# A change to a kernel

A Trainium2 kernel in raw Bass. Each change is traced through the code before it is run; then its result is given, and at the end why.

## The kernel

This version passes the check below. Parts that the changes do not touch are left out, as marked.

~~~python
from contextlib import ExitStack
import concourse.bass as bass
from concourse import mybir
ALU = mybir.AluOpType
ACT = mybir.ActivationFunctionType
F32 = mybir.dt.float32
AX_X = mybir.AxisListType.X
P = 128
EPS = 1e-5
SLOPE = 0.01
TAPS = [(dy, dx) for dy in (-1, 0, 1) for dx in (-1, 0, 1)]
PE_TAPS = [[4, 1, 7], [4, 1, 7]]
DVE_TAPS = [[t for t in range(9) if t not in PE_TAPS[o]] for o in range(2)]
def conv_preact_kernel(nc, x, w1t, b1, w2t, b2, a1t, a2t, rw, rb, out):
    B, C, H, W = x.shape
    HALVES = C // P
    HID = a1t.shape[1]
    GROUP = C // 32
    ROWS = 8
    CP = ROWS * W
    K = H // ROWS
    BANK = 512
    BROWS = BANK // W
    NPIX = H * W
    PITCH = W + 2
    NT = [len(DVE_TAPS[o]) for o in range(HALVES)]
# ... lines 27 to 29 left out
    x1_dram = nc.dram_tensor("x1_dram", [B, C, NPIX], F32, kind="Internal").ap()
    x1v = x1_dram.rearrange("b (o p) n -> p (b o) n", p=P)
    with ExitStack() as ctx:
        def sb(name, shape):
            return ctx.enter_context(nc.sbuf_tensor(name, shape, F32))
        def sem(name):
            return ctx.enter_context(nc.semaphore(name))
        body = sb("body", [P, HALVES, H + 2, PITCH])
# ... lines 38 to 40 left out
        unused = ctx.enter_context(nc.sbuf_tensor("unused", [P, 4, CP], mybir.dt.bfloat16))
# ... lines 42 to 47 left out
        taps = sb("taps", [P, HALVES, 9])
        vecs = sb("vecs", [P, 3, HALVES])
        b1c, b2c, rbc = (vecs[:, i, :] for i in range(3))
        ident = sb("ident", [P, P])
        group = sb("group", [P, P])
        diag = sb("diag", [P, HALVES, max(map(len, PE_TAPS)), P])
        minus_half = sb("minus_half", [P, 4])
        tap_sum = sb("tap_sum", [P, HALVES])
# ... lines 56 to 58 left out
        total = sb("total", [P, 8])
        u_part = sb("u_part", [P, 4, K + 2])
# ... lines 61 to 65 left out
        beta2 = sb("beta2", [P, HALVES])
# ... lines 67 to 71 left out
        var = sb("var", [P, 4])
        mean = sb("mean", [P, 4])
        gmean = sb("gmean", [P, 4])
        dev = sb("dev", [P, 4])
        tmp4 = sb("tmp4", [P, 4])
        grstd = sb("grstd", [P, 4])
        xs_ = sb("xs_", [P, HALVES])
        xr = sb("xr", [P, HALVES])
        pooled = sb("pooled", [P, HALVES])
# ... lines 81 to 83 left out
        alpha = sb("alpha", [P, HALVES])
        padk = sb("padk", [P, HALVES])
        u_neg_pivot = sb("u_neg_pivot", [P, HALVES])
        k_rows = sb("k_rows", [P, HALVES, 2])
        k_cols = sb("k_cols", [P, HALVES, 2])
        k_corner = sb("k_corner", [P, HALVES, 2, 2])
        uv = sb("uv", [P, 8, HALVES])
        u_scale = sb("u_scale", [P, HALVES])
        u_shift = sb("u_shift", [P, HALVES])
        relu_scale = sb("relu_scale", [P, HALVES])
        relu_shift = sb("relu_shift", [P, HALVES])
        slope_scale = sb("slope_scale", [P, HALVES])
        out_shift = sb("out_shift", [P, HALVES])
        ps_conv = ctx.enter_context(nc.psum_tensor("ps_conv", [P, HALVES, CP], F32))
        ps_dw = ctx.enter_context(nc.psum_tensor("ps_dw", [P, HALVES, CP], F32))
        ps_gm, ps_gq = ps_conv[:, 0, 0:4], ps_conv[:, 0, 4:8]
        ps_b1, ps_at = ps_conv[:, 0, 8:10], ps_conv[:, 0, 10:12]
        ps_hid = ps_conv[0:HID, 0, 12:13]
        ps_b2 = ps_dw[:, 1, 0:2]
        const_loaded = sem("const_loaded")
        const_pool = sem("const_pool")
# ... lines 105 to 113 left out
        x1_half = sem("x1_half")
        x1_squared = sem("x1_squared")
        dw_products = sem("dw_products")
        tap_added = sem("tap_added")
        u_written = sem("u_written")
        u_summed = sem("u_summed")
# ... lines 120 to 127 left out
        x_chain = sem("x_chain")
        a_chain = sem("a_chain")
        u_chain = sem("u_chain")
        edge_summed = sem("edge_summed")
        H_STEPS = ["top", "aggr0", "aggr1", "ve", "rstd", "w0", "w1", "prod", "neg", "beta"]
        G_STEPS = ["total", "dm", "dm2", "var", "var0", "mean", "prod", "gmean", "dev", "dev2",
                   "q", "prod2", "ve", "rstd"]
        X_STEPS = ["t", "t2", "te", "rstd", "s", "w0", "w1", "prod", "bias", "pivots", "upivot"]
        A_STEPS = ["pool", "hid", "copy", "leaky", "att", "sigmoid", "alpha", "k", "krows", "kcols",
                   "kcorner"]
        U_STEPS = ["rows", "cols", "corner", "total", "m", "m2", "var", "var0", "mean", "t", "t2",
                   "te", "rstd", "scale", "kw", "akw", "c0", "am", "mu", "d", "shift", "scale99",
                   "shift99", "scale01", "last"]
        CONST_CLEARED = 4
        CONST_DVE = CONST_CLEARED + sum(map(len, PE_TAPS)) + 3
        def after(steps, n, name):
            return n * len(steps) + steps.index(name) + 1
        def rows(o, first, count, c0=1, cn=W):
            return body[:, o, bass.ds(first, count), c0:c0 + cn]
        def grid(ap):
            return ap.rearrange("p (r w) -> p r w", w=W)
        block = ctx.enter_context(nc.Block())
# ... lines 150 to 255 left out
        def _(pe):
# ... lines 257 to 277 left out
            def conv2_weights(b):
                pe.wait_ge(h_chain, after(H_STEPS, b, "w1"))
                for o in range(HALVES):
                    for i in range(HALVES):
                        mm = pe.matmul(ps_b2[:, o:o + 1], w2_s[:, i, o * P:(o + 1) * P],
                                       h_mv[:, i, 0:1], start=i == 0, stop=i == HALVES - 1)
                mm.then_inc(h_chain, 1)
            def conv2_chunk(b, j, q, first=False):
                k = 2 * j + q
                if not first:
                    pe.wait_ge(x1_half, b * 2 * K + 2 * k)
                for o in range(HALVES):
                    for n in range(2):
                        for i in range(HALVES):
                            mm = pe.matmul(ps_conv[:, o, n * BANK:(n + 1) * BANK],
                                           w2_s[:, i, o * P:(o + 1) * P],
                                           rows(i, k * ROWS + 1 + n * BROWS, BROWS),
                                           start=i == 0, stop=i == HALVES - 1)
                mm.then_inc(conv2_done, 1)
            def dw_chunk(b, k, edge=None):
                pe.wait_ge(x1_half, b * 2 * K + 2 * (k + (1 if edge == "last" else 2)))
                for o in range(HALVES):
                    if edge != "first":
                        pe.wait_ge(u_written, b * 2 * K + 2 * k + o - 1)
                    for n in range(2):
                        for m, t in enumerate(PE_TAPS[o]):
                            dy, dx = TAPS[t]
                            mm = pe.matmul(ps_dw[:, o, n * BANK:(n + 1) * BANK], diag[:, o, m],
                                           rows(o, k * ROWS + 1 + dy + n * BROWS, BROWS, 1 + dx),
                                           start=m == 0, stop=m == len(PE_TAPS[o]) - 1)
                    mm.then_inc(dw_products, 1)
            def group_product(n, dst, src, before):
                pe.wait_ge(g_chain, after(G_STEPS, n, before))
                pe.matmul(dst, group[:], src, start=True, stop=True).then_inc(g_chain, 1)
            def x_bias(n):
                pe.wait_ge(x_chain, after(X_STEPS, n, "w1"))
                for o in range(HALVES):
                    for i in range(HALVES):
                        mm = pe.matmul(ps_b1[:, o:o + 1], w1_s[:, i, o * P:(o + 1) * P],
                                       mean[:, i:i + 1], start=i == 0, stop=i == HALVES - 1)
                mm.then_inc(x_chain, 1)
            def attention(b):
                pe.wait_ge(a_chain, after(A_STEPS, b, "pool"))
                for i in range(HALVES):
                    mm = pe.matmul(ps_hid, att1[:, i, :], pooled[:, i:i + 1],
                                   start=i == 0, stop=i == HALVES - 1)
                mm.then_inc(a_chain, 1)
                pe.wait_ge(a_chain, after(A_STEPS, b, "leaky"))
                for o in range(HALVES):
                    mm = pe.matmul(ps_at[:, o:o + 1], att2[:, o * P:(o + 1) * P], hidden[:],
                                   start=True, stop=True)
                mm.then_inc(a_chain, 1)
            def conv2_phase(b, last):
                conv2_weights(b)
                conv2_chunk(b, 0, 0, first=True)
                conv2_chunk(b, 0, 1)
                conv2_chunk(b, 1, 0)
                dw_chunk(b, 0, "first")
                conv2_chunk(b, 1, 1)
                dw_chunk(b, 1)
                with pe.Fori(2, K // 2) as j:
                    for q in range(2):
                        conv2_chunk(b, j, q)
                        dw_chunk(b, 2 * j + q - 2)
                dw_chunk(b, K - 2)
                group_product(b + 1, ps_gm, mean[:], "mean")
                group_product(b + 1, ps_gq, tmp4[:], "q")
                dw_chunk(b, K - 1, "last")
                if not last:
                    x_bias(b + 1)
                attention(b)
            pe.wait_ge(const_pool, 6)
            pe.wait_ge(const_loaded, 16 * 8)
            pe.wait_ge(const_dve, CONST_DVE)
            group_product(0, ps_gm, mean[:], "mean")
            group_product(0, ps_gq, tmp4[:], "q")
# ... lines 354 to 360 left out
        def _(act):
# ... lines 362 to 366 left out
            def store_out(b, k, q, o):
                act.wait_ge(out_ready, b * 2 * K + 2 * k + o + 1)
                act.dma_start(ov[:, bass.ds(b * HALVES + o, 1), bass.ds(k * CP, CP)],
                              fin_ring[:, q, o:o + 1]).then_inc(out_stored[2 * q + o], 16)
# ... lines 371 to 385 left out
            def after_x(b, k, o):
                act.wait_ge(x_summed, b * 2 * K + 2 * k + o + 1)
            def after_u(b, k, o):
                act.wait_ge(u_summed, b * 2 * K + 2 * k + o + 1)
            def after_x1(b, k, o):
                act.wait_ge(x1_squared, b * 2 * K + 2 * k + o + 1)
            def x1_squares(b, k, freed):
                for o in range(HALVES):
                    act.wait_ge(x1_half, b * 2 * K + 2 * k + o + 1)
                    if freed is not None:
                        freed(o)
                    nc.scalar.activation(grid(unused[:, o]), rows(o, k * ROWS + 1, ROWS), ACT.Square,
                                         bias=neg_pivot[:, 2 + o:3 + o],
                                         accum_out=part[:, 6 + o, bass.ds(k, 1)]).then_inc(x1_squared, 1)
            def u_sums(b, k, freed, skip_top=0, skip_bottom=0):
                n = ROWS - skip_top - skip_bottom
                for o in range(HALVES):
                    act.wait_ge(u_written, b * 2 * K + 2 * k + o + 1)
                    freed(o)
                    src = rows(o, k * ROWS + skip_top, n, 2, W - 2)
                    for m, func in enumerate((ACT.Identity, ACT.Square)):
                        dst = unused[:, 2 * (1 - o) + m]
                        made = nc.scalar.activation(grid(dst)[:, 0:n, 0:W - 2], src, func,
                                                    bias=u_neg_pivot[:, o:o + 1],
                                                    accum_out=u_part[:, 2 * m + o, bass.ds(k, 1)])
                    made.then_inc(u_summed, 1)
            def conv2_phase(b, last):
                def u_freed(k):
                    def freed(o):
                        if o == 1:
                            after_x1(b, k + 3, 1)
                        elif not last:
                            after_x(b + 1, k + 2, 1)
                        elif not isinstance(k, int):
                            after_u(b, k - 1, 0)
                    return freed
                def x_sums_next(j, q, freed):
                    if not last:
                        x_sums(b + 1, j, q, freed)
# ... lines 425 to 446 left out
                        x_sums_next(j, q, lambda o: after_u(b, k - 3, 0))
                u_sums(b, K - 3, lambda o: after_x(b + 1, K - 1, 1) if o == 0 and not last
                       else after_u(b, K - 4, o))
                act.wait_ge(a_chain, after(A_STEPS, b, "att"))
                nc.scalar.activation(attn[:], ps_at, ACT.Sigmoid).then_inc(a_chain, 1)
                u_sums(b, K - 2, lambda o: after_u(b, K - 3, o))
                u_sums(b, K - 1, lambda o: after_u(b, K - 2, o), skip_bottom=1)
                act.wait_ge(u_chain, after(U_STEPS, b, "corner"))
                for o in range(HALVES):
                    top_bottom = body[:, o, 0:H:H - 1, 1:W + 1]
                    left_right = body[:, o, 1:H - 1, 1:W + 1:W - 1]
                    for n, (src, r, w) in enumerate(((top_bottom, 2, W), (left_right, H - 2, 2))):
                        for m, func in enumerate((ACT.Identity, ACT.Square)):
                            dst = unused[:, 2 * n + m, o * 2 * W:o * 2 * W + r * w]
                            made = nc.scalar.activation(dst.rearrange("p (r w) -> p r w", w=w), src, func,
                                                        bias=u_neg_pivot[:, o:o + 1],
                                                        accum_out=u_part[:, 2 * m + o, K + n:K + n + 1])
                made.then_inc(edge_summed, 1)
            def relu_u(b, k, o):
                nc.scalar.activation(grid(ps_dw[:, o]), rows(o, k * ROWS, ROWS), ACT.Relu,
                                     bias=relu_shift[:, o:o + 1], scale=relu_scale[:, o:o + 1]
                                     ).then_inc(relu_done, 1)
            def write_h(b, k, o):
                act.wait_ge(conv1_done, b * 2 * K + 2 * k + o + 1)
                nc.scalar.activation(rows(o, k * ROWS + 1, ROWS), grid(ps_conv[:, o]), ACT.Relu,
                                     bias=bias1[:, o:o + 1]).then_inc(h_written, 1)
            def final_phase(b, conv1):
                def h_over_u(k):
                    for o in range(HALVES):
                        act.wait_ge(leaky_done, b * 2 * K + 2 * min_chunk(k) + o + 1)
                        write_h(b + 1, k, o)
                def min_chunk(k):
                    return k if isinstance(k, int) and k == K - 1 else k + 1
                def chunk(k, q):
                    for o in range(HALVES):
                        act.wait_ge(out_ready, b * 2 * K + 2 * k + o + 1)
                        relu_u(b, k + 1, o)
                    for o in range(HALVES):
                        store_out(b, k, q, o)
                    if conv1:
                        h_over_u(k)
                act.wait_ge(u_chain, after(U_STEPS, b, "last"))
                for o in range(HALVES):
                    relu_u(b, 0, o)
                with act.Fori(0, K // 2 - 1) as j:
# ... lines 492 to 496 left out
                for o in range(HALVES):
                    store_out(b, K - 1, 1, o)
            act.wait_ge(const_dve, CONST_CLEARED)
            for q in range(2):
                load_stat(0, q, q)
# ... lines 502 to 519 left out
        def _(dve):
            V = nc.vector
            def step(chain, steps, n, name, make):
                at = steps.index(name)
                if not (at == 0):
                    dve.wait_ge(chain, n * len(steps) + at)
                make().then_inc(chain, 1)
            def g_steps_to_mean(n):
                s = lambda name, make: step(g_chain, G_STEPS, n, name, make)
                s("total", lambda: V.reduce_sum(total[:], part[:], AX_X))
                s("dm", lambda: V.scalar_tensor_tensor(out=dm[:], in0=total[:, 0:4], scalar=1.0 / NPIX,
                                                       in1=neg_pivot[:], op0=ALU.mult, op1=ALU.add))
                s("dm2", lambda: V.tensor_tensor(tmp4[:], dm[:], dm[:], ALU.mult))
                s("var", lambda: V.scalar_tensor_tensor(out=var[:], in0=total[:, 4:8], scalar=1.0 / NPIX,
                                                        in1=tmp4[:], op0=ALU.mult, op1=ALU.subtract))
                s("var0", lambda: V.tensor_scalar(var[:], var[:], 0.0, None, ALU.max))
                s("mean", lambda: V.scalar_tensor_tensor(out=mean[:], in0=total[:, 0:4],
                                                         scalar=1.0 / NPIX, in1=add_back[:],
                                                         op0=ALU.mult, op1=ALU.add))
            def g_steps_to_q(n):
                s = lambda name, make: step(g_chain, G_STEPS, n, name, make)
                s("gmean", lambda: V.tensor_copy(gmean[:], ps_gm))
                s("dev", lambda: V.tensor_tensor(dev[:], mean[:], gmean[:], ALU.subtract))
                s("dev2", lambda: V.tensor_tensor(tmp4[:], dev[:], dev[:], ALU.mult))
                s("q", lambda: V.tensor_tensor(tmp4[:], tmp4[:], var[:], ALU.add))
            def g_steps_to_ve(n):
                step(g_chain, G_STEPS, n, "ve", lambda: V.tensor_scalar(tmp4[:], ps_gq, EPS, None, ALU.add))
            def x_steps_to_weights(n):
                s = lambda name, make: step(x_chain, X_STEPS, n, name, make)
                dve.wait_ge(g_chain, after(G_STEPS, n, "rstd"))
                s("t", lambda: V.tensor_tensor(xs_[:], var[:, 0:2], grstd[:, 0:2], ALU.mult))
                s("t2", lambda: V.tensor_tensor(xs_[:], xs_[:], grstd[:, 0:2], ALU.mult))
                s("te", lambda: V.tensor_scalar(xs_[:], xs_[:], EPS, None, ALU.add))
                dve.wait_ge(x_chain, after(X_STEPS, n, "rstd"))
                V.tensor_tensor(xs_[:], xr[:], grstd[:, 0:2], ALU.mult).then_inc(x_chain, 1)
                for i in range(HALVES):
                    s(f"w{i}", lambda i=i: V.tensor_scalar(w1_s[:, i, :], w1_raw[:, i, :],
                                                           xs_[:, i:i + 1], None, ALU.mult))
            def x_steps_to_end(n):
                s = lambda name, make: step(x_chain, X_STEPS, n, name, make)
                s("bias", lambda: V.tensor_tensor(bias1[:], b1c, ps_b1, ALU.subtract))
                s("pivots", lambda: V.tensor_scalar(neg_pivot[:, 2:4], mean[:, 0:2], -1.0, None, ALU.mult))
                s("upivot", lambda: V.tensor_tensor(u_neg_pivot[:], neg_pivot[:, 2:4], tap_sum[:], ALU.mult))
            def h_steps(b):
                s = lambda name, make: step(h_chain, H_STEPS, b, name, make)
                dve.wait_ge(h_counted, (b + 1) * 2 * K)
                s("top", lambda: V.memset(body[:, :, 0, :], 0.0))
                for i in range(HALVES):
                    V.bn_aggr(h_mv[:, i, :], h_stats[:, i].rearrange("p a b -> p (a b)")
                              ).then_inc(h_chain, 1)
                s("ve", lambda: V.tensor_scalar(h_ve[:], h_mv[:, :, 1], EPS, None, ALU.add))
                for i in range(HALVES):
                    s(f"w{i}", lambda i=i: V.tensor_scalar(w2_s[:, i, :], w2_raw[:, i, :],
                                                           h_rstd[:, i:i + 1], None, ALU.mult))
                s("neg", lambda: V.tensor_tensor(neg_beta2[:], ps_b2, b2c, ALU.subtract))
                s("beta", lambda: V.tensor_scalar(beta2[:], neg_beta2[:], -1.0, None, ALU.mult))
                dve.wait_ge(h_chain, after(H_STEPS, b, "beta"))
                V.tensor_copy(add_back[:, 2:4], beta2[:])
            def write_x1(b, j, q):
                k = 2 * j + q
                dve.wait_ge(conv2_done, b * K + k + 1)
                dve.wait_ge(x_loaded[q], 16 * (b * K + K // 2 + j + 1))
                for o in range(HALVES):
                    V.scalar_tensor_tensor(out=rows(o, k * ROWS + 1, ROWS), in0=grid(ps_conv[:, o]),
                                           scalar=neg_beta2[:, o:o + 1], in1=grid(x_ring[:, q, o]),
                                           op0=ALU.max, op1=ALU.add,
                                           accum_out=part[:, 2 + o, bass.ds(k, 1)]).then_inc(x1_half, 1)
            def write_u(b, k, j, q):
                taps_per_chunk = NT[0] + NT[1] - 2
                dve.wait_ge(dw_products, b * 2 * K + 2 * k + 2)
                dve.wait_ge(x1_squared, b * 2 * K + 2 * k + 2)
                dve.wait_ge(spilled[q], 32 * (b * (K // 2) + j + 1))
                done = 0
                for m in range(max(NT)):
                    for o in range(HALVES):
                        if m >= NT[o]:
                            continue
                        t = DVE_TAPS[o][m]
                        dy, dx = TAPS[t]
                        src = rows(o, k * ROWS + 1 + dy, ROWS, 1 + dx)
                        final = m == NT[o] - 1
                        if m > 0:
                            dve.wait_ge(tap_added, (b * K + k) * taps_per_chunk + done_at[o])
                        ins = V.scalar_tensor_tensor(
                            out=rows(o, k * ROWS, ROWS) if final else grid(ps_dw[:, o]),
                            in0=src, scalar=taps[:, o, t:t + 1], in1=grid(ps_dw[:, o]),
                            op0=ALU.mult, op1=ALU.add)
                        if final:
                            ins.then_inc(u_written, 1)
                        else:
                            ins.then_inc(tap_added, 1)
                            done += 1
                            done_at[o] = done
            done_at = [0, 0]
            def a_steps(b):
                s = lambda name, make: step(a_chain, A_STEPS, b, name, make)
                s("pool", lambda: V.tensor_tensor(pooled[:], dev[:, 2:4], grstd[:, 2:4], ALU.mult))
                s("copy", lambda: V.tensor_copy(hidden_raw[:], ps_hid))
                s("leaky", lambda: V.scalar_tensor_tensor(out=hidden[:], in0=hidden_raw[:], scalar=SLOPE,
                                                          in1=hidden_raw[:], op0=ALU.mult, op1=ALU.max))
            def a_steps_to_end(b):
                s = lambda name, make: step(a_chain, A_STEPS, b, name, make)
                s("alpha", lambda: V.tensor_tensor(alpha[:], attn[:], grstd[:, 2:4], ALU.mult))
                s("k", lambda: V.tensor_tensor(padk[:], gmean[:, 2:4], beta2[:], ALU.subtract))
                wide = padk[:].unsqueeze(2).to_broadcast([P, HALVES, 2])
                s("krows", lambda: V.tensor_tensor(k_rows[:], edge_rows[:], wide, ALU.mult))
                s("kcols", lambda: V.tensor_tensor(k_cols[:], edge_cols[:], wide, ALU.mult))
                corners = taps[:].rearrange("p o (y x) -> p o y x", x=3)[:, :, 0:3:2, 0:3:2]
                s("kcorner", lambda: V.tensor_tensor(
                    k_corner[:], corners,
                    padk[:].unsqueeze(2).unsqueeze(3).to_broadcast([P, HALVES, 2, 2]), ALU.mult))
            def u_steps(b):
                s = lambda name, make: step(u_chain, U_STEPS, b, name, make)
                dve.wait_ge(a_chain, after(A_STEPS, b, "kcorner"))
                dve.wait_ge(u_summed, (b + 1) * 2 * K)
                tb = body[:, :, 0:H:H - 1, 1:W + 1]
                s("rows", lambda: V.tensor_tensor(tb, tb, k_rows[:].unsqueeze(3).to_broadcast([P, 2, 2, W]), ALU.add))
                lr = body[:, :, 0:H, 1:W + 1:W - 1]
                s("cols", lambda: V.tensor_tensor(lr, lr, k_cols[:].unsqueeze(2).to_broadcast([P, 2, H, 2]), ALU.add))
                cc = body[:, :, 0:H:H - 1, 1:W + 1:W - 1]
                s("corner", lambda: V.tensor_tensor(cc, cc, k_corner[:], ALU.subtract))
                dve.wait_ge(edge_summed, b + 1)
                v = lambda i: uv[:, i, :]
                s("total", lambda: V.reduce_sum(u_total[:], u_part[:], AX_X))
                s("m", lambda: V.tensor_scalar(v(0), u_total[:, 0:2], 1.0 / NPIX, None, ALU.mult))
                s("m2", lambda: V.tensor_tensor(v(1), v(0), v(0), ALU.mult))
                s("var", lambda: V.scalar_tensor_tensor(out=v(1), in0=u_total[:, 2:4], scalar=1.0 / NPIX,
                                                        in1=v(1), op0=ALU.mult, op1=ALU.subtract))
                s("var0", lambda: V.tensor_scalar(v(1), v(1), 0.0, None, ALU.max))
                s("mean", lambda: V.tensor_tensor(v(0), v(0), u_neg_pivot[:], ALU.subtract))
                s("t", lambda: V.tensor_tensor(v(3), v(1), alpha[:], ALU.mult))
                s("t2", lambda: V.tensor_tensor(v(3), v(3), alpha[:], ALU.mult))
                s("te", lambda: V.tensor_scalar(v(3), v(3), EPS, None, ALU.add))
                s("scale", lambda: V.tensor_tensor(u_scale[:], alpha[:], v(4), ALU.mult))
                s("kw", lambda: V.tensor_tensor(v(5), padk[:], tap_sum[:], ALU.mult))
                s("akw", lambda: V.tensor_tensor(v(5), v(5), alpha[:], ALU.mult))
                s("c0", lambda: V.tensor_tensor(v(5), rbc, v(5), ALU.subtract))
                s("am", lambda: V.tensor_tensor(v(6), alpha[:], v(0), ALU.mult))
                s("mu", lambda: V.tensor_tensor(v(6), v(6), v(5), ALU.add))
                s("d", lambda: V.tensor_tensor(v(7), v(5), v(6), ALU.subtract))
                s("shift", lambda: V.tensor_tensor(u_shift[:], v(7), v(4), ALU.mult))
                s("scale99", lambda: V.tensor_scalar(relu_scale[:], u_scale[:], 1.0 - SLOPE, None, ALU.mult))
                s("shift99", lambda: V.tensor_scalar(relu_shift[:], u_shift[:], 1.0 - SLOPE, None, ALU.mult))
                s("scale01", lambda: V.tensor_scalar(slope_scale[:], u_scale[:], SLOPE, None, ALU.mult))
                s("last", lambda: V.scalar_tensor_tensor(out=out_shift[:], in0=u_shift[:], scalar=SLOPE,
                                                         in1=beta2[:], op0=ALU.mult, op1=ALU.add))
            def conv2_phase(b, last):
                write_x1(b, 0, 0)
                write_x1(b, 0, 1)
                write_x1(b, 1, 0)
                write_u(b, 0, 0, 0)
                write_x1(b, 1, 1)
                write_u(b, 1, 0, 1)
                with dve.Fori(2, K // 2) as j:
                    for q in range(2):
                        write_x1(b, j, q)
                        write_u(b, 2 * j + q - 2, j - 1, q)
                dve.wait_ge(x1_squared, (b + 1) * 2 * K)
                dve.wait_ge(x_summed, (b + 2) * 2 * K if not last else B * 2 * K)
                g_steps_to_mean(b + 1)
                write_u(b, K - 2, K // 2 - 1, 0)
                g_steps_to_q(b + 1)
                g_steps_to_ve(b + 1)
                write_u(b, K - 1, K // 2 - 1, 1)
                dve.wait_ge(g_chain, after(G_STEPS, b + 1, "rstd"))
                if not last:
                    x_steps_to_weights(b + 1)
                a_steps(b)
                a_steps_to_end(b)
                u_steps(b)
                if not last:
                    x_steps_to_end(b + 1)
            def make_out(b, j, q):
                at = b * 2 * K + 4 * j + 2 * q
                for o in range(HALVES):
                    dve.wait_ge(relu_done, at + o + 1)
                    V.scalar_tensor_tensor(out=grid(ps_dw[:, o]), in0=rows(o, (2 * j + q) * ROWS, ROWS),
                                           scalar=slope_scale[:, o:o + 1], in1=grid(ps_dw[:, o]),
                                           op0=ALU.mult, op1=ALU.add).then_inc(leaky_done, 1)
                for o in range(HALVES):
                    dve.wait_ge(fin_loaded[2 * q + o], 16 * (b * (K // 2) + j + 1))
                    dve.wait_ge(leaky_done, at + o + 1)
                    V.scalar_tensor_tensor(out=fin_ring[:, q, o], in0=ps_dw[:, o],
                                           scalar=out_shift[:, o:o + 1], in1=fin_ring[:, q, o],
                                           op0=ALU.add, op1=ALU.add).then_inc(out_ready, 1)
            def count_h(b, j, q):
                for o in range(HALVES):
                    dve.wait_ge(h_written, b * 2 * K + 4 * j + 2 * q + o + 1)
                    for n in range(2):
                        k2 = 4 * j + 2 * q + n
                        ins = V.bn_stats(h_stats[:, o, bass.ds(k2, 1), :].rearrange("p a b -> p (a b)"),
                                         rows(o, 2 * (2 * j + q) * BROWS + 1 + n * BROWS, BROWS))
                    ins.then_inc(h_counted, 1)
# ... lines 713 to 724 left out
            V.reduce_sum(edge_cols[:], taps[:].rearrange("p o (y x) -> p o x y", x=3)[:, :, 0:3:2, :],
                         AX_X).then_inc(const_dve, 1)
            V.reduce_sum(tap_sum[:], taps[:], AX_X).then_inc(const_dve, 1)
            dve.wait_ge(const_dve, CONST_DVE)
            dve.wait_ge(x_summed, 2 * K)
            g_steps_to_mean(0)
            g_steps_to_q(0)
            g_steps_to_ve(0)
            x_steps_to_weights(0)
            x_steps_to_end(0)
            with dve.Fori(0, K // 2) as j:
                for q in range(2):
                    count_h(0, j, q)
# ... lines 738 to 753 left out
def kernel(**inputs):
# ... lines 755 to 757 left out
    C = inputs["x"].shape[1]
# ... lines 759 to 771 left out
    aps = [nc.dram_tensor(f"in_{n}", a.shape, mybir.dt.from_np(a.dtype), kind="ExternalInput").ap()
           for n, a in arrays.items()]
    out = nc.dram_tensor("out_0", inputs["x"].shape, F32, kind="ExternalOutput").ap()
# ... lines 775 to 778 left out
~~~

## The check

Each version is built for the chip and then run in the instruction-level simulator with its race detector on. The run must end, and the outputs must be finite and agree with the reference within bounds. A version can fail by a data race, a semaphore race, a deadlock, NaN or inf, wrong values, a read of memory that it has not written, or a refusal by the build. The simulator fills memory that was never written with NaN and refuses most reads of bytes that still belong to an earlier tile. The race detector takes semaphore waits and drains, with what follows from them, as order. Queue order serves between TensorE's matmuls and transposes, except in the row-tile case below; on another engine it does not order a compute instruction's write after an earlier compute instruction's read, whatever the distance. It also counts as data races, when nothing orders them, two engines on one PSUM bank and 32-partition quadrant, reads included; two matmuls from different row tiles of one tiling mode into one bank and quadrant; and two Pool instructions in which different Q7 cores both read or both write the same 16 partitions, the cores being counted from each operand's start partition. A wait on an engine's compute instruction covers its earlier compute instructions. Most reads of SBUF or PSUM bytes last written under another tensor's name are refused, padding included.

## Change 1, to the kernel above

~~~diff
--- before.py
+++ after.py
@@ -88,8 +88,6 @@
         k_cols = sb("k_cols", [P, HALVES, 2])
         k_corner = sb("k_corner", [P, HALVES, 2, 2])
         uv = sb("uv", [P, 8, HALVES])
-        u_scale = sb("u_scale", [P, HALVES])
-        u_shift = sb("u_shift", [P, HALVES])
         relu_scale = sb("relu_scale", [P, HALVES])
         relu_shift = sb("relu_shift", [P, HALVES])
         slope_scale = sb("slope_scale", [P, HALVES])
@@ -129,15 +127,17 @@
         a_chain = sem("a_chain")
         u_chain = sem("u_chain")
         edge_summed = sem("edge_summed")
+        m_chain = sem("m_chain")
         H_STEPS = ["top", "aggr0", "aggr1", "ve", "rstd", "w0", "w1", "prod", "neg", "beta"]
         G_STEPS = ["total", "dm", "dm2", "var", "var0", "mean", "prod", "gmean", "dev", "dev2",
                    "q", "prod2", "ve", "rstd"]
         X_STEPS = ["t", "t2", "te", "rstd", "s", "w0", "w1", "prod", "bias", "pivots", "upivot"]
         A_STEPS = ["pool", "hid", "copy", "leaky", "att", "sigmoid", "alpha", "k", "krows", "kcols",
-                   "kcorner"]
-        U_STEPS = ["rows", "cols", "corner", "total", "m", "m2", "var", "var0", "mean", "t", "t2",
-                   "te", "rstd", "scale", "kw", "akw", "c0", "am", "mu", "d", "shift", "scale99",
-                   "shift99", "scale01", "last"]
+                   "kcorner", "kw", "akw", "c0"]
+        U_STEPS = ["top", "cols", "corner", "bottom0", "cols0", "corner0", "bottom1", "cols1",
+                   "corner1", "total", "m", "m2", "var", "vt", "vt2", "te", "rstd", "rscale", "rshift",
+                   "sscale", "oshift", "last"]
+        M_STEPS = ["mean", "am", "mu", "d"]
         CONST_CLEARED = 4
         CONST_DVE = CONST_CLEARED + sum(map(len, PE_TAPS)) + 3
         def after(steps, n, name):
@@ -294,18 +294,20 @@
                                            rows(i, k * ROWS + 1 + n * BROWS, BROWS),
                                            start=i == 0, stop=i == HALVES - 1)
                 mm.then_inc(conv2_done, 1)
+            def dw_half(b, k, o, edge=None):
+                pe.wait_ge(x1_half, b * 2 * K + 2 * (k + (1 if edge == "last" else 2)))
+                if edge != "first":
+                    pe.wait_ge(u_written, b * 2 * K + 2 * k + o - 1)
+                for n in range(2):
+                    for m, t in enumerate(PE_TAPS[o]):
+                        dy, dx = TAPS[t]
+                        mm = pe.matmul(ps_dw[:, o, n * BANK:(n + 1) * BANK], diag[:, o, m],
+                                       rows(o, k * ROWS + 1 + dy + n * BROWS, BROWS, 1 + dx),
+                                       start=m == 0, stop=m == len(PE_TAPS[o]) - 1)
+                mm.then_inc(dw_products, 1)
             def dw_chunk(b, k, edge=None):
-                pe.wait_ge(x1_half, b * 2 * K + 2 * (k + (1 if edge == "last" else 2)))
-                for o in range(HALVES):
-                    if edge != "first":
-                        pe.wait_ge(u_written, b * 2 * K + 2 * k + o - 1)
-                    for n in range(2):
-                        for m, t in enumerate(PE_TAPS[o]):
-                            dy, dx = TAPS[t]
-                            mm = pe.matmul(ps_dw[:, o, n * BANK:(n + 1) * BANK], diag[:, o, m],
-                                           rows(o, k * ROWS + 1 + dy + n * BROWS, BROWS, 1 + dx),
-                                           start=m == 0, stop=m == len(PE_TAPS[o]) - 1)
-                    mm.then_inc(dw_products, 1)
+                for o in range(HALVES):
+                    dw_half(b, k, o, edge)
             def group_product(n, dst, src, before):
                 pe.wait_ge(g_chain, after(G_STEPS, n, before))
                 pe.matmul(dst, group[:], src, start=True, stop=True).then_inc(g_chain, 1)
@@ -316,12 +318,13 @@
                         mm = pe.matmul(ps_b1[:, o:o + 1], w1_s[:, i, o * P:(o + 1) * P],
                                        mean[:, i:i + 1], start=i == 0, stop=i == HALVES - 1)
                 mm.then_inc(x_chain, 1)
-            def attention(b):
+            def attention_hidden(b):
                 pe.wait_ge(a_chain, after(A_STEPS, b, "pool"))
                 for i in range(HALVES):
                     mm = pe.matmul(ps_hid, att1[:, i, :], pooled[:, i:i + 1],
                                    start=i == 0, stop=i == HALVES - 1)
                 mm.then_inc(a_chain, 1)
+            def attention_out(b):
                 pe.wait_ge(a_chain, after(A_STEPS, b, "leaky"))
                 for o in range(HALVES):
                     mm = pe.matmul(ps_at[:, o:o + 1], att2[:, o * P:(o + 1) * P], hidden[:],
@@ -339,13 +342,16 @@
                     for q in range(2):
                         conv2_chunk(b, j, q)
                         dw_chunk(b, 2 * j + q - 2)
-                dw_chunk(b, K - 2)
+                dw_half(b, K - 2, 0)
                 group_product(b + 1, ps_gm, mean[:], "mean")
                 group_product(b + 1, ps_gq, tmp4[:], "q")
-                dw_chunk(b, K - 1, "last")
+                dw_half(b, K - 2, 1)
                 if not last:
                     x_bias(b + 1)
-                attention(b)
+                attention_hidden(b)
+                dw_half(b, K - 1, 0, "last")
+                attention_out(b)
+                dw_half(b, K - 1, 1, "last")
             pe.wait_ge(const_pool, 6)
             pe.wait_ge(const_loaded, 16 * 8)
             pe.wait_ge(const_dve, CONST_DVE)
@@ -397,8 +403,8 @@
                     nc.scalar.activation(grid(unused[:, o]), rows(o, k * ROWS + 1, ROWS), ACT.Square,
                                          bias=neg_pivot[:, 2 + o:3 + o],
                                          accum_out=part[:, 6 + o, bass.ds(k, 1)]).then_inc(x1_squared, 1)
-            def u_sums(b, k, freed, skip_top=0, skip_bottom=0):
-                n = ROWS - skip_top - skip_bottom
+            def u_sums(b, k, freed, skip_top=0):
+                n = ROWS - skip_top
                 for o in range(HALVES):
                     act.wait_ge(u_written, b * 2 * K + 2 * k + o + 1)
                     freed(o)
@@ -447,21 +453,29 @@
                         x_sums_next(j, q, lambda o: after_u(b, k - 3, 0))
                 u_sums(b, K - 3, lambda o: after_x(b + 1, K - 1, 1) if o == 0 and not last
                        else after_u(b, K - 4, o))
+                u_sums(b, K - 2, lambda o: after_u(b, K - 3, o))
                 act.wait_ge(a_chain, after(A_STEPS, b, "att"))
                 nc.scalar.activation(attn[:], ps_at, ACT.Sigmoid).then_inc(a_chain, 1)
-                u_sums(b, K - 2, lambda o: after_u(b, K - 3, o))
-                u_sums(b, K - 1, lambda o: after_u(b, K - 2, o), skip_bottom=1)
                 act.wait_ge(u_chain, after(U_STEPS, b, "corner"))
-                for o in range(HALVES):
-                    top_bottom = body[:, o, 0:H:H - 1, 1:W + 1]
-                    left_right = body[:, o, 1:H - 1, 1:W + 1:W - 1]
-                    for n, (src, r, w) in enumerate(((top_bottom, 2, W), (left_right, H - 2, 2))):
+                after_u(b, K - 2, 1)
+                for o in range(HALVES):
+                    top = rows(o, 0, 1)
+                    left_right = body[:, o, 1:H - ROWS, 1:W + 1:W - 1]
+                    for n, (src, r, w) in enumerate(((top, 1, W), (left_right, H - ROWS - 1, 2))):
                         for m, func in enumerate((ACT.Identity, ACT.Square)):
                             dst = unused[:, 2 * n + m, o * 2 * W:o * 2 * W + r * w]
                             made = nc.scalar.activation(dst.rearrange("p (r w) -> p r w", w=w), src, func,
                                                         bias=u_neg_pivot[:, o:o + 1],
                                                         accum_out=u_part[:, 2 * m + o, K + n:K + n + 1])
                 made.then_inc(edge_summed, 1)
+                act.wait_ge(edge_summed, b + 1)
+                for o in range(HALVES):
+                    act.wait_ge(u_chain, after(U_STEPS, b, f"corner{o}"))
+                    for m, func in enumerate((ACT.Identity, ACT.Square)):
+                        made = nc.scalar.activation(grid(unused[:, 2 * o + m]), rows(o, H - ROWS, ROWS),
+                                                    func, bias=u_neg_pivot[:, o:o + 1],
+                                                    accum_out=u_part[:, 2 * m + o, K - 1:K])
+                    made.then_inc(u_summed, 1)
             def relu_u(b, k, o):
                 nc.scalar.activation(grid(ps_dw[:, o]), rows(o, k * ROWS, ROWS), ACT.Relu,
                                      bias=relu_shift[:, o:o + 1], scale=relu_scale[:, o:o + 1]
@@ -485,7 +499,7 @@
                         store_out(b, k, q, o)
                     if conv1:
                         h_over_u(k)
-                act.wait_ge(u_chain, after(U_STEPS, b, "last"))
+                act.wait_ge(u_chain, after(U_STEPS, b, "rshift"))
                 for o in range(HALVES):
                     relu_u(b, 0, o)
                 with act.Fori(0, K // 2 - 1) as j:
@@ -555,10 +569,12 @@
                 for i in range(HALVES):
                     s(f"w{i}", lambda i=i: V.tensor_scalar(w1_s[:, i, :], w1_raw[:, i, :],
                                                            xs_[:, i:i + 1], None, ALU.mult))
-            def x_steps_to_end(n):
+            def x_steps_to_bias(n):
                 s = lambda name, make: step(x_chain, X_STEPS, n, name, make)
                 s("bias", lambda: V.tensor_tensor(bias1[:], b1c, ps_b1, ALU.subtract))
                 s("pivots", lambda: V.tensor_scalar(neg_pivot[:, 2:4], mean[:, 0:2], -1.0, None, ALU.mult))
+            def u_pivot_step(n):
+                s = lambda name, make: step(x_chain, X_STEPS, n, name, make)
                 s("upivot", lambda: V.tensor_tensor(u_neg_pivot[:], neg_pivot[:, 2:4], tap_sum[:], ALU.mult))
             def h_steps(b):
                 s = lambda name, make: step(h_chain, H_STEPS, b, name, make)
@@ -584,36 +600,23 @@
                                            scalar=neg_beta2[:, o:o + 1], in1=grid(x_ring[:, q, o]),
                                            op0=ALU.max, op1=ALU.add,
                                            accum_out=part[:, 2 + o, bass.ds(k, 1)]).then_inc(x1_half, 1)
-            def write_u(b, k, j, q):
-                taps_per_chunk = NT[0] + NT[1] - 2
-                dve.wait_ge(dw_products, b * 2 * K + 2 * k + 2)
-                dve.wait_ge(x1_squared, b * 2 * K + 2 * k + 2)
+            def write_u(b, k, j, q, o):
+                dve.wait_ge(dw_products, b * 2 * K + 2 * k + o + 1)
+                dve.wait_ge(x1_squared, b * 2 * K + 2 * k + o + 1)
                 dve.wait_ge(spilled[q], 32 * (b * (K // 2) + j + 1))
-                done = 0
-                for m in range(max(NT)):
-                    for o in range(HALVES):
-                        if m >= NT[o]:
-                            continue
-                        t = DVE_TAPS[o][m]
-                        dy, dx = TAPS[t]
-                        src = rows(o, k * ROWS + 1 + dy, ROWS, 1 + dx)
-                        final = m == NT[o] - 1
-                        if m > 0:
-                            dve.wait_ge(tap_added, (b * K + k) * taps_per_chunk + done_at[o])
-                        ins = V.scalar_tensor_tensor(
-                            out=rows(o, k * ROWS, ROWS) if final else grid(ps_dw[:, o]),
-                            in0=src, scalar=taps[:, o, t:t + 1], in1=grid(ps_dw[:, o]),
-                            op0=ALU.mult, op1=ALU.add)
-                        if final:
-                            ins.then_inc(u_written, 1)
-                        else:
-                            ins.then_inc(tap_added, 1)
-                            done += 1
-                            done_at[o] = done
-            done_at = [0, 0]
-            def a_steps(b):
+                before = o * (NT[0] - 1)
+                for m, t in enumerate(DVE_TAPS[o]):
+                    dy, dx = TAPS[t]
+                    final = m == NT[o] - 1
+                    if m > 0:
+                        dve.wait_ge(tap_added, (b * K + k) * (NT[0] + NT[1] - 2) + before + m)
+                    ins = V.scalar_tensor_tensor(
+                        out=rows(o, k * ROWS, ROWS) if final else grid(ps_dw[:, o]),
+                        in0=rows(o, k * ROWS + 1 + dy, ROWS, 1 + dx), scalar=taps[:, o, t:t + 1],
+                        in1=grid(ps_dw[:, o]), op0=ALU.mult, op1=ALU.add)
+                    ins.then_inc(u_written if final else tap_added, 1)
+            def hidden_steps(b):
                 s = lambda name, make: step(a_chain, A_STEPS, b, name, make)
-                s("pool", lambda: V.tensor_tensor(pooled[:], dev[:, 2:4], grstd[:, 2:4], ALU.mult))
                 s("copy", lambda: V.tensor_copy(hidden_raw[:], ps_hid))
                 s("leaky", lambda: V.scalar_tensor_tensor(out=hidden[:], in0=hidden_raw[:], scalar=SLOPE,
                                                           in1=hidden_raw[:], op0=ALU.mult, op1=ALU.max))
@@ -628,67 +631,96 @@
                 s("kcorner", lambda: V.tensor_tensor(
                     k_corner[:], corners,
                     padk[:].unsqueeze(2).unsqueeze(3).to_broadcast([P, HALVES, 2, 2]), ALU.mult))
+                s("kw", lambda: V.tensor_tensor(v(5), padk[:], tap_sum[:], ALU.mult))
+                s("akw", lambda: V.tensor_tensor(v(5), v(5), alpha[:], ALU.mult))
+                s("c0", lambda: V.tensor_tensor(v(5), rbc, v(5), ALU.subtract))
+            def v(i):
+                return uv[:, i, :]
+            def edge_steps(b):
+                s = lambda name, make: step(u_chain, U_STEPS, b, name, make)
+                dve.wait_ge(a_chain, after(A_STEPS, b, "c0"))
+                dve.wait_ge(u_summed, b * 2 * K + 2 * (K - 1))
+                t = body[:, :, 0, 1:W + 1]
+                s("top", lambda: V.tensor_tensor(t, t, k_rows[:, :, 0:1].to_broadcast([P, HALVES, W]), ALU.add))
+                n = H - ROWS
+                lr = body[:, :, 0:n, 1:W + 1:W - 1]
+                s("cols", lambda: V.tensor_tensor(lr, lr, k_cols[:].unsqueeze(2).to_broadcast([P, HALVES, n, 2]), ALU.add))
+                c = body[:, :, 0, 1:W + 1:W - 1]
+                s("corner", lambda: V.tensor_tensor(c, c, k_corner[:, :, 0, :], ALU.subtract))
+            def last_edge_steps(b, o):
+                s = lambda name, make: step(u_chain, U_STEPS, b, name, make)
+                r = body[:, o, H - 1, 1:W + 1]
+                dve.wait_ge(u_written, b * 2 * K + 2 * (K - 1) + o + 1)
+                s(f"bottom{o}", lambda: V.tensor_scalar(r, r, k_rows[:, o, 1:2], None, ALU.add))
+                lr = body[:, o, H - ROWS:H, 1:W + 1:W - 1]
+                s(f"cols{o}", lambda: V.tensor_tensor(lr, lr, k_cols[:, o:o + 1, :].to_broadcast([P, ROWS, 2]), ALU.add))
+                c = body[:, o, H - 1, 1:W + 1:W - 1]
+                s(f"corner{o}", lambda: V.tensor_tensor(c, c, k_corner[:, o, 1, :], ALU.subtract))
             def u_steps(b):
                 s = lambda name, make: step(u_chain, U_STEPS, b, name, make)
-                dve.wait_ge(a_chain, after(A_STEPS, b, "kcorner"))
+                side = lambda name, make: step(m_chain, M_STEPS, b, name, make)
                 dve.wait_ge(u_summed, (b + 1) * 2 * K)
-                tb = body[:, :, 0:H:H - 1, 1:W + 1]
-                s("rows", lambda: V.tensor_tensor(tb, tb, k_rows[:].unsqueeze(3).to_broadcast([P, 2, 2, W]), ALU.add))
-                lr = body[:, :, 0:H, 1:W + 1:W - 1]
-                s("cols", lambda: V.tensor_tensor(lr, lr, k_cols[:].unsqueeze(2).to_broadcast([P, 2, H, 2]), ALU.add))
-                cc = body[:, :, 0:H:H - 1, 1:W + 1:W - 1]
-                s("corner", lambda: V.tensor_tensor(cc, cc, k_corner[:], ALU.subtract))
-                dve.wait_ge(edge_summed, b + 1)
-                v = lambda i: uv[:, i, :]
                 s("total", lambda: V.reduce_sum(u_total[:], u_part[:], AX_X))
                 s("m", lambda: V.tensor_scalar(v(0), u_total[:, 0:2], 1.0 / NPIX, None, ALU.mult))
                 s("m2", lambda: V.tensor_tensor(v(1), v(0), v(0), ALU.mult))
                 s("var", lambda: V.scalar_tensor_tensor(out=v(1), in0=u_total[:, 2:4], scalar=1.0 / NPIX,
                                                         in1=v(1), op0=ALU.mult, op1=ALU.subtract))
-                s("var0", lambda: V.tensor_scalar(v(1), v(1), 0.0, None, ALU.max))
-                s("mean", lambda: V.tensor_tensor(v(0), v(0), u_neg_pivot[:], ALU.subtract))
-                s("t", lambda: V.tensor_tensor(v(3), v(1), alpha[:], ALU.mult))
-                s("t2", lambda: V.tensor_tensor(v(3), v(3), alpha[:], ALU.mult))
+                s("vt", lambda: V.scalar_tensor_tensor(out=v(3), in0=v(1), scalar=0.0, in1=alpha[:],
+                                                       op0=ALU.max, op1=ALU.mult))
+                s("vt2", lambda: V.tensor_tensor(v(3), v(3), alpha[:], ALU.mult))
                 s("te", lambda: V.tensor_scalar(v(3), v(3), EPS, None, ALU.add))
-                s("scale", lambda: V.tensor_tensor(u_scale[:], alpha[:], v(4), ALU.mult))
-                s("kw", lambda: V.tensor_tensor(v(5), padk[:], tap_sum[:], ALU.mult))
-                s("akw", lambda: V.tensor_tensor(v(5), v(5), alpha[:], ALU.mult))
-                s("c0", lambda: V.tensor_tensor(v(5), rbc, v(5), ALU.subtract))
-                s("am", lambda: V.tensor_tensor(v(6), alpha[:], v(0), ALU.mult))
-                s("mu", lambda: V.tensor_tensor(v(6), v(6), v(5), ALU.add))
-                s("d", lambda: V.tensor_tensor(v(7), v(5), v(6), ALU.subtract))
-                s("shift", lambda: V.tensor_tensor(u_shift[:], v(7), v(4), ALU.mult))
-                s("scale99", lambda: V.tensor_scalar(relu_scale[:], u_scale[:], 1.0 - SLOPE, None, ALU.mult))
-                s("shift99", lambda: V.tensor_scalar(relu_shift[:], u_shift[:], 1.0 - SLOPE, None, ALU.mult))
-                s("scale01", lambda: V.tensor_scalar(slope_scale[:], u_scale[:], SLOPE, None, ALU.mult))
-                s("last", lambda: V.scalar_tensor_tensor(out=out_shift[:], in0=u_shift[:], scalar=SLOPE,
-                                                         in1=beta2[:], op0=ALU.mult, op1=ALU.add))
+                side("mean", lambda: V.tensor_tensor(v(0), v(0), u_neg_pivot[:], ALU.subtract))
+                side("am", lambda: V.tensor_tensor(v(6), alpha[:], v(0), ALU.mult))
+                side("mu", lambda: V.tensor_tensor(v(6), v(6), v(5), ALU.add))
+                side("d", lambda: V.tensor_tensor(v(7), v(5), v(6), ALU.subtract))
+                dve.wait_ge(m_chain, after(M_STEPS, b, "d"))
+                s("rscale", lambda: V.scalar_tensor_tensor(out=relu_scale[:], in0=alpha[:], scalar=1.0 - SLOPE,
+                                                           in1=v(4), op0=ALU.mult, op1=ALU.mult))
+                s("rshift", lambda: V.scalar_tensor_tensor(out=relu_shift[:], in0=v(7), scalar=1.0 - SLOPE,
+                                                           in1=v(4), op0=ALU.mult, op1=ALU.mult))
+                s("sscale", lambda: V.scalar_tensor_tensor(out=slope_scale[:], in0=alpha[:], scalar=SLOPE,
+                                                           in1=v(4), op0=ALU.mult, op1=ALU.mult))
+                s("oshift", lambda: V.scalar_tensor_tensor(out=v(2), in0=v(7), scalar=SLOPE,
+                                                           in1=v(4), op0=ALU.mult, op1=ALU.mult))
+                s("last", lambda: V.tensor_tensor(out_shift[:], v(2), beta2[:], ALU.add))
             def conv2_phase(b, last):
                 write_x1(b, 0, 0)
                 write_x1(b, 0, 1)
                 write_x1(b, 1, 0)
-                write_u(b, 0, 0, 0)
+                write_u(b, 0, 0, 0, 0)
+                write_u(b, 0, 0, 0, 1)
                 write_x1(b, 1, 1)
-                write_u(b, 1, 0, 1)
+                write_u(b, 1, 0, 1, 0)
+                write_u(b, 1, 0, 1, 1)
                 with dve.Fori(2, K // 2) as j:
                     for q in range(2):
                         write_x1(b, j, q)
-                        write_u(b, 2 * j + q - 2, j - 1, q)
+                        for o in range(HALVES):
+                            write_u(b, 2 * j + q - 2, j - 1, q, o)
                 dve.wait_ge(x1_squared, (b + 1) * 2 * K)
                 dve.wait_ge(x_summed, (b + 2) * 2 * K if not last else B * 2 * K)
                 g_steps_to_mean(b + 1)
-                write_u(b, K - 2, K // 2 - 1, 0)
                 g_steps_to_q(b + 1)
                 g_steps_to_ve(b + 1)
-                write_u(b, K - 1, K // 2 - 1, 1)
+                write_u(b, K - 2, K // 2 - 1, 0, 0)
                 dve.wait_ge(g_chain, after(G_STEPS, b + 1, "rstd"))
+                step(a_chain, A_STEPS, b, "pool",
+                     lambda: V.tensor_tensor(pooled[:], dev[:, 2:4], grstd[:, 2:4], ALU.mult))
                 if not last:
                     x_steps_to_weights(b + 1)
-                a_steps(b)
+                write_u(b, K - 2, K // 2 - 1, 0, 1)
+                hidden_steps(b)
+                if not last:
+                    x_steps_to_bias(b + 1)
+                write_u(b, K - 1, K // 2 - 1, 1, 0)
                 a_steps_to_end(b)
+                edge_steps(b)
+                last_edge_steps(b, 0)
+                write_u(b, K - 1, K // 2 - 1, 1, 1)
+                last_edge_steps(b, 1)
                 u_steps(b)
                 if not last:
-                    x_steps_to_end(b + 1)
+                    u_pivot_step(b + 1)
             def make_out(b, j, q):
                 at = b * 2 * K + 4 * j + 2 * q
                 for o in range(HALVES):
@@ -731,7 +763,8 @@
             g_steps_to_q(0)
             g_steps_to_ve(0)
             x_steps_to_weights(0)
-            x_steps_to_end(0)
+            x_steps_to_bias(0)
+            u_pivot_step(0)
             with dve.Fori(0, K // 2) as j:
                 for q in range(2):
                     count_h(0, j, q)
~~~

### Trace

1. Hunks in order.
- `u_scale` and `u_shift` are removed from SBUF; semaphore `m_chain` is added.
- `A_STEPS` grows to 14, `U_STEPS` becomes 22 names, `M_STEPS` has 4.
- PE: `dw_chunk` splits into `dw_half`, `attention` into two; the tail interleaves `ps_dw` halves with `ps_gm`, `ps_gq`, `ps_b1`, `ps_hid`, `ps_at` (all bank 0 of `ps_conv`).
- ACT: `skip_bottom` goes; `u_sums(K-2)` precedes the sigmoid; edge sums cover row 0 and side columns of rows 1..H-9; the last chunk is summed whole into `u_part[.., K-1]`.
- ACT `final_phase` waits for "rshift", not "last".
- DVE: `x_steps_to_end` splits; `write_u` is per half; new `edge_steps`, `last_edge_steps`; `u_steps` gains a side chain; the tail is reordered.

2. Left out: `u_rsqrt`, `group_rsqrts`, `x_sums`, `spill_x1`, parts of ACT's `conv2_phase` and `final_phase`. H is not printed; CP = 2·512 gives W = 128.

3. Do the `write_u` counts hold? NT = [6, 6], ten `tap_added` increments per chunk. For b=0, k=0: half 0 waits 1..5, half 1 (`before` = 5) waits 6..10. For k=1: 11..15, 16..20. For k=K-1 the last wait is 10K. Each value is the increment of the previous instruction. `dw_products >= 2k+o+1` names the half's own matmuls; `dw_half` waits `u_written >= 2k+o-1`, the final write of (k-1, o), before overwriting `ps_dw[:, o]`. The final tap writes rows 8k..8k+7 of half o, which `x1_squares` of chunk k reads; `x1_squared >= 2k+o+1` covers that read.

4. Does the tail deadlock? PE order: dw(K-2,0), prod, prod2, dw(K-2,1), x_bias, hid, dw(K-1,0), att, dw(K-1,1). DVE order: mean, gmean..q, ve, u(K-2,0), pool, weights, u(K-2,1), copy, leaky, bias, pivots, u(K-1,0), alpha..c0, edges. Prod needs "mean", prod2 needs "q", both issued before any tail `write_u`. x_bias needs "w1", issued before u(K-2,1). dw(K-1,0) needs u(K-2,0). att needs "leaky". ACT: `u_sums(K-2)` needs u(K-2,1), which needs dw(K-2,1) and the spill; the sigmoid then needs att; "alpha" needs the sigmoid; `edge_steps` needs `u_summed >= 2K-2`, raised before the sigmoid. ACT's last sums wait "corner0" (6) and "corner1" (9); DVE reaches both without ACT, then waits `u_summed >= 2K`. The printed waits form no cycle.

5. Bank 0 of `ps_conv`: do two engines meet there? The accesses in sequence:
- PE prod writes after "mean". Before the change the same wait applied; "total" follows `x1_squared >= (b+1)*2K`, which follows the last `write_x1` read of `ps_conv`.
- DVE gmean reads after prod; prod2 waits "q", later on DVE; "ve" waits prod2.
- x_bias waits "w1" and hid waits "pool", both after "ve" on DVE.

Then DVE "copy" reads `ps_hid` after `a_chain >= 2` (hid), and x_bias precedes hid in PE order, so both writes are done.

6. The moved step: `x_steps_to_bias(b + 1)` now stands directly after `hidden_steps(b)`. DVE issues, for b=0:
- "copy" (a_chain → 3), "leaky" (a_chain → 4),
- `dve.wait_ge(x_chain, 11 + 8)`, then `V.tensor_tensor(bias1[:], b1c, ps_b1, ALU.subtract)`, a read of `ps_conv[:, 0, 8:10]` on all 128 partitions.

PE's `attention_out` has one wait, `pe.wait_ge(a_chain, after(A_STEPS, b, "leaky"))` = 4, then writes `ps_at = ps_conv[:, 0, 10:12]`. Columns 8..11 are bytes 32..47 of a partition: same 2 KiB bank, all four quadrants (`att2[:, o*P:(o+1)*P]` gives 128 outputs).

7. Is att ordered after "bias"? PE's waits before att: `x1_half >= 2K`, `u_written >= 2K-3` (u(K-2,0)) in dw(K-1,0), and "leaky". All name DVE instructions earlier than "bias". The wait for u(K-2,1), value 2K-2, belongs to dw(K-1,1), after att, and is also earlier than "bias". Nothing puts "bias" first.

8. Is "bias" ordered after att? DVE's waits up to that point: `x_chain >= 19` (x_bias), `a_chain >= 3`, `dw_products >= 2K-2` (dw(K-2,1)). Each names a matmul issued before att. The first DVE wait that follows att is "alpha" (`a_chain >= 6`), two calls later. In the passing version "bias" came after `u_steps`, behind "alpha", so the order existed; the move removed it. The Trainium skill, in "PSUM — Partial Sum Buffer", states that two engines on one bank and quadrant collide even at disjoint columns, and the check counts such a pair as a race. Finding: an unordered PE write and DVE read on bank 0, for every b that is not last.

9. The sigmoid on ACT reads `ps_at` after `a_chain >= 5`. ACT's other waits (`u_written >= 2K-2`) precede "bias" too, so ACT's read and DVE's read of bank 0 are a second unordered pair. Condition: `if not last`; with B = 1 neither pair occurs. B is not printed; the kernel carries a `b + 1` pipeline (`x_bias(b + 1)`, `write_h(b + 1, ...)`), which points to B > 1.

10. The side chain. `side("mean")` is index 0 of `M_STEPS`, so `step` emits no wait. It rewrites `v(0)`, written by "m" and read by "m2". "var" waited `u_chain` for "m2" before it, so both are complete. "am" reads `v(5)`-free operands; "mu" reads `v(5)`, covered by the wait on "c0" in `edge_steps`. "rscale" waits index 17, the "rstd" increment from the unseen `u_rsqrt`, and `m_chain >= 4`. `v(2)` is written by "oshift" before "last" reads it.

11. Edges and sums. Row 0 of u for `top`: `u_summed >= 2K-2` covers ACT's reads of chunks to K-2, which skip columns 1 and W. `edge_steps` "cols" modifies half 1 rows 0..H-9; dw(K-1,1) reads from row 8(K-1) = H-8 upward, outside. `unused` is reused by the last sums after `act.wait_ge(edge_summed, b + 1)`. DVE no longer waits on `edge_summed`, but `u_summed >= 2K` comes from later ACT instructions. Coverage: row 0 full, sides 1..H-9 (H-9 rows, matching `H - ROWS - 1`), last eight rows whole; every pixel once. "pivots" overwrites `neg_pivot[:, 2:4]` after `x1_squared >= 2K`. "upivot" follows the `u_summed` wait.

12. `final_phase`: `relu_u` needs `relu_scale` and `relu_shift`, both done at "rshift" (19), which also follows the last `write_u` read of `ps_dw`. `make_out` waits only `relu_done`, which implies "rshift", yet reads `slope_scale` ("sscale", 20) as its scalar. "oshift" and "last" waited on 20 earlier in DVE's queue, closing that. `out_shift` comes from "last" (22): the reader waits `leaky_done`, a later DVE instruction, which covers it.

13. Weighing. Counts, coverage and the printed wait graph hold. The fault of steps 6–8 is missing order on every schedule when B > 1, and is met in the tail of image 0's conv2 phase, before the pair in step 9 and before anything in `u_steps`. Forecast: the detector reports a data race on bank 0 of `ps_conv` between the "bias" read of `ps_b1` and the `ps_at` matmul.

Verdict before the run: it fails with a data race (chance of passing: 6 in 100).

### Result

The version failed with a data race.

~~~text
PsumBankConflict: PSUM bank conflict (core 0): PE WRITE(ps_conv) and the earlier DVE READ(ps_conv) both use PSUM bank 0, partitions 0-31, and nothing orders them: the earlier instruction is DVE instruction #339 and engine PE is only synchronized with DVE instructions through #338.
Prior Instruction I-4112 : DVE TensorTensor wait:S[x_chain]>=R[DVE_tmp_4109] out=[dt.float32@bias1_set:[[2, 128], [1, 2]]] in=[dt.float32@vecs_set:[[6, 128], [1, 2]], dt.float32@ps_conv_set+8:[[2048, 128], [1, 2]]] op=AluOpType.subtract  update:S[x_chain]++1
Current Instruction I-1330 :  PE Matmult wait:S[a_chain]>=R[PE_tmp_1327] out=[dt.float32@ps_conv_set+10:[[2048, 128], [1, 1]]] in=[dt.float32@hidden_set:[[1, 64], [1, 1]], dt.float32@att2_set:[[256, 64], [1, 128]]] start_tensor_calc=True stop_tensor_calc=True tile_size=(64, 128) tile_position=(0, 0) 
~~~

## Trying a fix

Steps 6 to 8 found this: #339 is the "bias" read of `ps_conv_set+8`, and PE, through its wait on "leaky", knows only #338. Step 9's sigmoid pair shares the cause. Placing "bias" behind "alpha" orders both, since "alpha" waits for the sigmoid, which waited for att.

~~~diff
--- before.py
+++ after.py
@@ -711,8 +711,8 @@
                 write_u(b, K - 2, K // 2 - 1, 0, 1)
                 hidden_steps(b)
+                write_u(b, K - 1, K // 2 - 1, 1, 0)
+                a_steps_to_end(b)
                 if not last:
                     x_steps_to_bias(b + 1)
-                write_u(b, K - 1, K // 2 - 1, 1, 0)
-                a_steps_to_end(b)
                 edge_steps(b)
                 last_edge_steps(b, 0)
~~~

After "alpha" both the `ps_at` writes and the sigmoid's read of bank 0 are complete, and PE's only remaining tail work is in `ps_dw`. The order of `x_chain` steps and every count stay the same, and no printed tail wait needs "bias". A left-out conv1 wait that names "bias" would again cover the sigmoid, as it did before the change. The remaining risk is a second fault in the edge sums or at a left-out wait. Chance of passing: 87 in 100.

The patched version passed the check.

The pass confirms that "bias" behind "alpha" is ordered after att and the sigmoid; the patched version was not run on a chip. It cures the fault and gives up issuing "bias" and "pivots" before the last chunk's half 0. The forecast's "no printed tail wait needs "bias"" is false: the `step` wait of "pivots" needs its increment, but follows it in DVE's queue. What it says of conv1's wait is a guess at left-out lines.

## Why change 1 failed

The rule is the check's and matches the Trainium skill, "PSUM — Partial Sum Buffer": two engines on one bank and quadrant collide even at disjoint columns, raising `PSUM_COLLISION` with corrupted reads. On a chip the fault would show when the two accesses overlap in time (not run).

In the original kernel the same views were safe because "bias" stood after `u_steps`, behind "alpha".

The trace in hindsight. Steps 6 to 8 decided it and named the pair of the message. Four details are wrong. Step 4 says that DVE reaches "corner0" and "corner1" without ACT, yet "alpha" waits for ACT's sigmoid and `edge_steps` for ACT's `u_summed`; only ACT's edge sums and last sums are not needed. Step 8 says that each listed wait names a matmul, yet `a_chain >= 3` is raised by DVE's own "copy"; the wait that names the hid matmuls is "copy"'s, with value 2. In step 12 only "oshift" waits on 20; "last" waits on 21, which implies it. In step 3 `x1_squares` of chunk k reads rows 8k+1..8k+8, so row 8k is read by chunk k-1, whose lower count the same wait covers. None of these changes a conclusion.

Step 9 guessed B > 1 from the `b + 1` pipeline; I-4112 meeting an `attention_out` matmul settles it, since that "bias" runs only `if not last`. Its sigmoid pair was not reported: not run to that point. Step 4 rested on the left-out `spill_x1` and `group_rsqrts`, step 10 on `u_rsqrt`; the patched version, which differs from the failing one only in where `x_steps_to_bias(b + 1)` stands, supports their closings in the simulator.

To carry over. When a step that reads or writes PSUM is moved in an engine's order, list every view that shares its bank and 32-partition quadrant, and check that each access from another engine is ordered with the moved one by waits or drains, or by what follows from them, in one direction or the other. Disjoint columns of one bank and quadrant give no protection; separate banks do, and so do separate quadrants of one bank.
